# Second route's LayerNorm statistics moved into the attention stage, with one up-front reciprocal-root pass on GpSimd

A Trainium2 kernel in raw Bass, reviewed for correctness before it was run.

## The reference

~~~python
import numpy as np
import jax
import jax.numpy as jnp
def _softmax(x, axis=-1):
    return jax.nn.softmax(x, axis=axis)
def _gelu(x):
    return jax.nn.gelu(x, approximate=True)
def _silu(x):
    return jax.nn.silu(x)
def _sigmoid(x):
    return jax.nn.sigmoid(x)
def _layernorm(x, axis=-1, eps=1e-05):
    m = jnp.mean(x, axis=axis, keepdims=True)
    v = jnp.var(x, axis=axis, keepdims=True)
    return (x - m) / jnp.sqrt(v + eps)
def _scatter_add(tgt, idx, src, axis=0):
    return tgt.at[idx].add(src)
def _segment_sum(src, seg, n):
    return jax.ops.segment_sum(src, seg, n)
kernel_name = 'mk_macaron_d1_jaxref_r4_f59096'
def setup_inputs(seed: int=0):
    np.random.seed(seed)
    _w = jnp.asarray
    def _L0_attn_setup():
        import jax, jax.numpy as jnp
        import numpy as np
        B, S, D = (2, 512, 512)
        HQ = 16
        DH = D // HQ
        key = jax.random.key(seed)
        ks = jax.random.split(key, 9)
        sd = 1.0 / np.sqrt(D)
        return {'x': jax.random.normal(ks[0], (B, S, D), jnp.float32), 'Wq': jax.random.normal(ks[1], (D, D), jnp.float32) * sd, 'bq': jnp.zeros((D,), jnp.float32), 'Wk': jax.random.normal(ks[2], (D, DH), jnp.float32) * sd, 'bk': jnp.zeros((DH,), jnp.float32), 'Wv': jax.random.normal(ks[3], (D, DH), jnp.float32) * sd, 'bv': jnp.zeros((DH,), jnp.float32), 'Wo': jax.random.normal(ks[4], (D, D), jnp.float32) * sd, 'bo': jnp.zeros((D,), jnp.float32)}
    _L0_attn_in = _L0_attn_setup()
    def _L0_ffn_setup():
        import jax, jax.numpy as jnp
        import numpy as np
        TOPK = 6
        CAP = 256
        ROUTE_SCALE = 1.0
        key = jax.random.key(seed)
        k = jax.random.split(key, 6)
        B, T, C = (2, 512, 512)
        E, H, HS = (64, 64, 128)
        std = 0.01
        return {'x': jax.random.normal(k[0], (B, T, C), jnp.float32), 'w_gate': jax.random.normal(k[1], (C, E), jnp.float32) * std, 'w_shared_up': jax.random.normal(k[2], (C, 2 * HS), jnp.float32) * std, 'w_shared_down': jax.random.normal(k[3], (HS, C), jnp.float32) * std, 'w_up': jax.random.normal(k[4], (E, C, 2 * H), jnp.float32) * std, 'w_down': jax.random.normal(k[5], (E, H, C), jnp.float32) * std}
    _L0_ffn_in = _L0_ffn_setup()
    _d = {'L0_attn_x': _L0_attn_in['x'], 'L0_attn_Wq': _L0_attn_in['Wq'], 'L0_attn_bq': _L0_attn_in['bq'], 'L0_attn_Wk': _L0_attn_in['Wk'], 'L0_attn_bk': _L0_attn_in['bk'], 'L0_attn_Wv': _L0_attn_in['Wv'], 'L0_attn_bv': _L0_attn_in['bv'], 'L0_attn_Wo': _L0_attn_in['Wo'], 'L0_attn_bo': _L0_attn_in['bo'], 'L0_ffn_w_gate': _L0_ffn_in['w_gate'], 'L0_ffn_w_shared_up': _L0_ffn_in['w_shared_up'], 'L0_ffn_w_shared_down': _L0_ffn_in['w_shared_down'], 'L0_ffn_w_up': _L0_ffn_in['w_up'], 'L0_ffn_w_down': _L0_ffn_in['w_down']}
    _x0 = _d['L0_attn_x']
    _d['L0_attn_x'] = jax.random.normal(jax.random.fold_in(jax.random.key(seed), 1), (2, 2048, 512), dtype=_x0.dtype)
    del _x0
    return _d
def reference(L0_attn_x, L0_attn_Wq, L0_attn_bq, L0_attn_Wk, L0_attn_bk, L0_attn_Wv, L0_attn_bv, L0_attn_Wo, L0_attn_bo, L0_ffn_w_gate, L0_ffn_w_shared_up, L0_ffn_w_shared_down, L0_ffn_w_up, L0_ffn_w_down):
    def _L0_attn_ref(x, Wq, bq, Wk, bk, Wv, bv, Wo, bo):
        import jax, jax.numpy as jnp
        import numpy as np
        B, S, D = (2, 512, 512)
        HQ = 16
        DH = D // HQ
        b, s, d = x.shape
        scale = jnp.sqrt(jnp.asarray(DH, x.dtype))
        q = (x @ Wq + bq).reshape(b, s, HQ, DH).transpose(0, 2, 1, 3)
        k = x @ Wk + bk
        v = x @ Wv + bv
        scores = jnp.einsum('bhsd,btd->bhst', q, k) / scale
        attn = jax.nn.softmax(scores, axis=-1)
        out = jnp.einsum('bhst,btd->bhsd', attn, v)
        out = out.transpose(0, 2, 1, 3).reshape(b, s, HQ * DH)
        return out @ Wo + bo
    def _L0_ffn_ref(x, w_gate, w_shared_up, w_shared_down, w_up, w_down):
        import jax, jax.numpy as jnp
        import numpy as np
        TOPK = 6
        CAP = 256
        ROUTE_SCALE = 1.0
        B, T, C = x.shape
        E = w_gate.shape[1]
        x_flat = x.reshape(-1, C)
        N = x_flat.shape[0]
        su = x_flat @ w_shared_up
        y_s, g_s = jnp.split(su, 2, axis=-1)
        shared = jax.nn.silu(g_s) * y_s @ w_shared_down
        scores = jax.nn.sigmoid(x_flat @ w_gate)
        _, topk_idx = jax.lax.top_k(scores, TOPK)
        w = jnp.take_along_axis(scores, topk_idx, axis=-1)
        w = w / w.sum(-1, keepdims=True) * ROUTE_SCALE
        flat_e = topk_idx.reshape(-1)
        oh = jax.nn.one_hot(flat_e, E, dtype=jnp.int32)
        pos = jnp.take_along_axis(jnp.cumsum(oh, axis=0), flat_e[:, None], axis=1)[:, 0] - 1
        valid = pos < CAP
        pos_c = jnp.where(valid, pos, CAP - 1)
        token_ids = jnp.repeat(jnp.arange(N), TOPK)
        x_disp = jnp.zeros((E, CAP, C), x.dtype).at[flat_e, pos].set(x_flat[token_ids], mode='drop')
        up = jnp.einsum('ecd,edh->ech', x_disp, w_up)
        g_r, v_r = jnp.split(up, 2, axis=-1)
        h_r = jax.nn.silu(g_r) * v_r
        out_r = jnp.einsum('ech,ehd->ecd', h_r, w_down)
        y_ts = out_r[flat_e, pos_c]
        y_ts = jnp.where(valid[:, None], y_ts, 0.0)
        routed = (y_ts.reshape(N, TOPK, C) * w[:, :, None]).sum(axis=1)
        return (shared + routed).reshape(B, T, C)
    x = L0_attn_x
    x = x + 0.5 * _L0_ffn_ref(_layernorm(x, axis=-1), L0_ffn_w_gate, L0_ffn_w_shared_up, L0_ffn_w_shared_down, L0_ffn_w_up, L0_ffn_w_down)
    x = x + _L0_attn_ref(_layernorm(x, axis=-1), L0_attn_Wq, L0_attn_bq, L0_attn_Wk, L0_attn_bk, L0_attn_Wv, L0_attn_bv, L0_attn_Wo, L0_attn_bo)
    x = x + 0.5 * _L0_ffn_ref(_layernorm(x, axis=-1), L0_ffn_w_gate, L0_ffn_w_shared_up, L0_ffn_w_shared_down, L0_ffn_w_up, L0_ffn_w_down)
    return x
_drawn_inputs = setup_inputs
def setup_inputs(seed=0):
    import zlib
    import numpy as np
    out = dict(_drawn_inputs(seed))
    spreads = {'L0_attn_bq': (0.0, 0.8),
     'L0_attn_bk': (0.0, 0.8),
     'L0_attn_bv': (0.0, 0.1),
     'L0_attn_bo': (0.0, 0.1)}
    factors = {'L0_ffn_w_gate': 8.0,
     'L0_ffn_w_shared_up': 8.0,
     'L0_ffn_w_shared_down': 8.0,
     'L0_ffn_w_up': 8.0,
     'L0_ffn_w_down': 8.0}
    for name, (base, spread) in spreads.items():
        noise = np.random.default_rng([zlib.crc32(name.encode()), seed]).standard_normal(out[name].shape)
        drawn = base * np.exp(spread * noise) if base else spread * noise
        out[name] = jnp.asarray(drawn.astype(out[name].dtype))
    for name, factor in factors.items():
        out[name] = (out[name] * factor).astype(out[name].dtype)
    return out
~~~

## The kernel before

This version passed the check below.

Parts that the change does not touch are left out, as marked.

~~~python
from contextlib import ExitStack
import concourse.bass as bass
from concourse import mybir
F32 = mybir.dt.float32
F32R = mybir.dt.float32r
BF16 = mybir.dt.bfloat16
U32 = mybir.dt.uint32
ALU = mybir.AluOpType
ACT = mybir.ActivationFunctionType
X = mybir.AxisListType.X
P = 128
B, S, C = 2, 2048, 512
N = B * S
NT = N // P
CK = C // P
E, H, HS = 64, 64, 128
TOPK, CAP = 6, 256
EPS = 1e-5
ROW = C + E
HALVES = CAP // P
TURN = 4
NTURN = NT // TURN
DH, HQ = 32, 16
HG = 4
QT = 512
STEPS = S // P
CHUNKS = N // QT
GPC = HQ // HG
GROUPS = CHUNKS * GPC
A = 32
def begin(eng, *sems):
    for s in sems:
        eng.sem_inc(s, A)
class Memory:
    def __init__(self, nc, ctx, tag):
        self.nc, self.ctx, self.tag, self.made = nc, ctx, tag, []
    def sb(self, name, shape, dt=F32):
        return self.ctx.enter_context(self.nc.sbuf_tensor(f"{self.tag}_{name}", shape, dt))
    def ps(self, name, shape, dt=F32):
        return self.ctx.enter_context(self.nc.psum_tensor(f"{self.tag}_{name}", shape, dt))
    def sem(self, name):
        self.made.append(self.nc.alloc_semaphore(f"{self.tag}_{name}"))
# ... lines 43 to 48 left out
def setup(nc, ctx):
    m = Memory(nc, ctx, "c")
    k = {
        "ident": m.sb("ident", [P, P]),
        "tri": m.sb("tri", [P, P], BF16),
        "ones": m.sb("ones", [P, P], BF16),
        "ones32": m.sb("ones32", [P, 32]),
        "half": m.sb("half", [P, 1]),
        "expert": m.sb("expert", [P, E]),
        "place": m.sb("place", [P, CAP], BF16),
        "lane1": m.sb("lane1", [P, 1]),
        "beyond": m.sb("beyond", [P, 1]),
        "table": m.sb("table", [P, E, HALVES], U32),
        "pool_on": m.sem("pool_on"),
        "dve_on": m.sem("dve_on"),
        "sp_on": m.sem("sp_on"),
    }
    s_set = m.sem("set")
    with nc.Block() as block:
        @block.gpsimd
        def _(pool):
            begin(pool, s_set)
            pool.memset(k["ident"][:, :], 0.0).then_inc(s_set, 1)
            pool.memset(k["tri"][:, :], 1.0).then_inc(s_set, 1)
            pool.memset(k["ones"][:, :], 1.0).then_inc(s_set, 1)
            pool.memset(k["ones32"][:, :], 1.0).then_inc(s_set, 1)
            pool.memset(k["half"][:, :], -0.5).then_inc(s_set, 1)
            pool.iota(k["expert"][:, :], pattern=[[1, E]], base=0, channel_multiplier=0,
                      allow_small_or_imprecise_dtypes=True).then_inc(s_set, 1)
            pool.iota(k["place"][:, :], pattern=[[1, CAP]], base=0, channel_multiplier=0,
                      allow_small_or_imprecise_dtypes=True).then_inc(s_set, 1)
            pool.iota(k["lane1"][:, :], pattern=[[0, 1]], base=1, channel_multiplier=1,
                      allow_small_or_imprecise_dtypes=True).then_inc(s_set, 1)
            pool.iota(k["beyond"][:, :], pattern=[[0, 1]], base=N + 1, channel_multiplier=1,
                      allow_small_or_imprecise_dtypes=True).then_inc(s_set, 1)
            pool.wait_ge(s_set, A + 9)
            pool.sem_inc(k["pool_on"], 1)
            pool.affine_select(out=k["ident"][:, :], in_=k["ident"][:, :], compare_op=ALU.not_equal, fill=1.0,
                               base=0, pattern=[[-1, P]], channel_multiplier=1).then_inc(s_set, 1)
            pool.affine_select(out=k["tri"][:, :], in_=k["tri"][:, :], compare_op=ALU.is_gt, fill=0.0,
                               base=0, pattern=[[1, P]], channel_multiplier=-1).then_inc(s_set, 1)
            pool.wait_ge(s_set, A + 11)
            pool.sem_inc(k["pool_on"], 1)
    return k
def route(nc, tag, k, wts, x_d, xn_d, sums, copy_x, prep=None, later=None, kept=None, first=None):
    w_gate, w_su, w_sd = wts
    XB, RING, HOTS = 3, 4, 2 * TURN
    QT = TURN * P
    STEPS = 17
    x_view = x_d.rearrange("(i t p) c -> i p t c", t=TURN, p=P)
    row_view = xn_d[0:N, :].rearrange("(i t p) c -> i p t c", t=TURN, p=P)
    half_view = sums[1][0:N, :].rearrange("(i t p) c -> i p t c", t=TURN, p=P)
    with ExitStack() as ctx:
        m = Memory(nc, ctx, tag)
        wg = m.sb("wg", [P, CK, E])
        if kept is None:
            wsu = m.sb("wsu", [P, CK, 2 * HS])
            wsd = m.sb("wsd", [P, C])
        zero = m.sb("zero", [P, ROW])
        xt = [m.sb(f"xt{b}", [P, TURN, C]) for b in range(XB)]
        stats = m.sb("stats", [P, 2, TURN, 6])
        mv = m.sb("mv", [P, 3, TURN, 2])
        ve = m.sb("ve", [P, 2, TURN])
        rstd = m.sb("rstd", [P, 2, TURN])
        mean = m.sb("mean", [P, 2, TURN])
        shift = m.sb("shift", [P, 2, TURN])
        xn = m.sb("xn", [P, RING, TURN, ROW])
        xT = [m.sb(f"xT{b}", [P, CK, QT]) for b in range(2 if kept is None else 0)]
        sc = [m.sb(f"sc{b}", [P, TURN, E]) for b in range(3)]
        if kept is None:
            sg = m.sb("sg", [P, QT])
            gs = m.sb("gs", [P, QT])
            hs = m.sb("hs", [P, 2, QT])
            sh = [m.sb(f"sh{b}", [P, TURN, C]) for b in range(2)]
        v8 = m.sb("v8", [P, TURN, 8])
        i8 = m.sb("i8", [P, TURN, 8], U32)
        i8f = m.sb("i8f", [P, TURN, 8])
        eq = [m.sb(f"eq{b}", [P, TURN, TOPK, E], BF16) for b in range(2)]
        eqv = [m.sb(f"eqv{b}", [P, TURN, TOPK, 2, E], BF16) for b in range(2)]
# ... lines 128 to 191 left out
        with nc.Block() as block:
            @block.sync
            def _(sp):
                begin(sp, s_w, *s_x, s_x0, *s_so, s_row, s_nil)
                def load(i):
                    if i >= XB:
                        sp.wait_ge(s_xn, A + (i - XB + 1) * TURN)
                    sp.dma_start(xt[i % XB][:, :, :], x_view[i, :, :, :]).then_inc(s_x[i % XB], 16)
                for h, done in enumerate((s_x[0], s_x0)):
                    sp.dma_start(xt[0][:, 2 * h:2 * h + 2, :], x_view[0, :, 2 * h:2 * h + 2, :]).then_inc(done, 16)
                if kept is None:
                    sp.dma_start(wsu[:, :, :], w_su.rearrange("(k p) e -> p k e", p=P)).then_inc(s_w, 16)
# ... lines 204 to 208 left out
                sp.wait_ge(s_zero, A + 1)
                sp.dma_start(xn_d[N:N + P, :], zero[:, :]).then_inc(s_nil, 16)
                for part in sums:
                    sp.dma_start(part[N:N + P, :], zero[:, 0:C]).then_inc(s_nil, 16)
                for i in range(NTURN):
                    if comes(i + XB):
                        load(i + XB)
                    if copy_x:
                        own_rows = slice(i * QT, (i + 1) * QT)
                        sp.dma_start(sums[0][own_rows, :].rearrange("(p n) c -> p (n c)", p=P),
                                     x_d[own_rows, :].rearrange("(p n) c -> p (n c)", p=P)).then_inc(s_nil, 16)
                    if kept is None:
                        sp.wait_ge(s_sh, A + (i + 1) * TURN)
# ... lines 222 to 229 left out
                    sp.wait_ge(s_wd, A + i + 1)
                    sp.dma_start(row_view[i, :, :, :], xn[:, i % RING, :, :]).then_inc(s_row, 16)
                if prep:
                    begin(sp, prep["in"])
# ... lines 234 to 236 left out
                sp.wait_ge(s_row, A + 16 * NTURN)
                sp.wait_ge(s_nil, A + 16 * (3 + (NTURN if copy_x else 0)))
            @block.gpsimd
            def _(pool):
                begin(pool, s_rd, s_rs, s_eqp, s_zero)
                pool.memset(zero[:, :], 0.0).then_inc(s_zero, 1)
                def rsqrt(i, tiles):
                    own = slice(tiles[0], tiles[-1] + 1)
                    n = i + 1 if i or tiles[0] else 0
                    pool.wait_ge(s_ve, A + n + 1)
                    pool.sem_inc(k["pool_on"], 1)
                    pool.wait_ge(s_xn, A + (i - 1) * TURN)
                    pool.sem_inc(k["pool_on"], 1)
                    pool.tensor_tensor(rstd[:, i % 2, own], ve[:, i % 2, own],
                                       k["half"][:, :].to_broadcast([P, len(tiles)]), ALU.pow).then_inc(s_rd, 1)
                    pool.wait_ge(s_rd, A + 2 * n + 1)
                    pool.sem_inc(k["pool_on"], 1)
                    pool.tensor_tensor(mean[:, i % 2, own], mv[:, i % 3, own, 0], rstd[:, i % 2, own], ALU.mult
                                       ).then_inc(s_rd, 1)
                    pool.wait_ge(s_rd, A + 2 * n + 2)
                    pool.sem_inc(k["pool_on"], 1)
                    pool.tensor_scalar(shift[:, i % 2, own], mean[:, i % 2, own], -1.0, None, ALU.mult
                                       ).then_inc(s_rs, 1)
                def places(i):
                    own = slice(0, TURN // 2 if i == NTURN - 1 else TURN)
                    n = own.stop
                    pool.wait_ge(s_pc, A + i + 1)
                    pool.sem_inc(k["pool_on"], 1)
                    pool.wait_ge(s_pd, A + i)
                    pool.sem_inc(k["pool_on"], 1)
                    pool.tensor_tensor(eqp[:, own, :, :], eq[i % 2][:, own, :, :],
                                       count[:, own, :].unsqueeze(2).to_broadcast([P, n, TOPK, E]), ALU.mult
                                       ).then_inc(s_eqp, 1)
                for i in range(-2, NTURN + 1):
                    if comes(i - 1):
                        places(i - 1)
                    if i + 2 == 0:
                        rsqrt(0, range(2))
                        rsqrt(0, range(2, TURN))
                    elif comes(i + 2):
                        rsqrt(i + 2, range(TURN))
            @block.tensor
            def _(pe):
                begin(pe, s_tr, s_ug, s_uh, s_gt, s_dn, s_pos, s_oh)
                def transposes(i, j):
                    t = i * TURN + j
                    pe.wait_ge(s_xn, A + t + 1)
                    pe.wait_ge(s_xT, A + t - 1)
                    for c in range(CK):
# ... lines 286 to 319 left out
                def enter(i, j):
# ... lines 321 to 328 left out
                    ins.then_inc(s_oh, 1)
                pe.wait_ge(s_w, A + (3 if kept is None else 1) * 16)
                for i in range(-1, NTURN + 1):
                    if comes(i - 1):
# ... lines 333 to 344 left out
                for j in range(TURN):
                    enter(NTURN - 1, j)
                pe.wait_ge(s_tab, A + 2)
                for h in range(HALVES):
                    for e in range(2):
                        ins = pe.matmul(pP[:, h * E:(h + 1) * E], slots_f[:, h * P:(h + 1) * P],
                                        k["ident"][:, e * E:(e + 1) * E], start=e == 0, stop=e == 1)
                ins.then_inc(s_tab, 1)
            @block.scalar
            def _(act):
                begin(act, s_xn, s_xT, s_sg, s_sc, s_sh, s_pc, s_ev)
                def normalise(i, tiles):
                    act.wait_ge(s_rs, A + (i + 2 if i or tiles[0] else 1))
                    if i >= RING:
                        act.wait_ge(s_row, A + (i - RING + 1) * 16)
                        act.wait_ge(s_tr, A + (i - RING + 1) * TURN)
                    for j in tiles:
                        act.activation(xn[:, i % RING, j, 0:C], xt[i % XB][:, j, :], ACT.Identity,
                                       scale=rstd[:, i % 2, j:j + 1], bias=shift[:, i % 2, j:j + 1]).then_inc(s_xn, 1)
                def copy_T(i, j):
                    t = i * TURN + j
                    act.wait_ge(s_tr, A + t + 1)
                    if j == 0 and kept is None:
                        act.wait_ge(s_gt, A + i - 1)
                    act.activation(tile_T(i, j), pT[:, t % 2, :, :], ACT.Copy).then_inc(s_xT, 1)
                def copy_places(i):
                    act.wait_ge(s_pos, A + i + 1)
                    act.wait_ge(s_eqp, A + i)
                    act.activation(count[:, :, :], pP[:, 0:TURN * E].rearrange("p (j e) -> p j e", e=E), ACT.Copy
                                   ).then_inc(s_pc, 1)
                def valued(i):
# ... lines 376 to 391 left out
                def shared(i, j):
                    act.wait_ge(s_dn, A + i * TURN + (j + 1))
                    if j == 0:
                        act.wait_ge(s_so[i % 2], A + i // 2 * 16)
                    act.activation(sh[i % 2][:, j, :], pD[:, :], ACT.Copy, scale=0.5).then_inc(s_sh, 1)
                for i in range(-1, NTURN + 1):
                    if comes(i - 1):
# ... lines 399 to 418 left out
            def _(dve):
                begin(dve, s_mo, s_ag, s_ve, s_sel, s_gs, s_hs, s_mask, s_wd, s_pd, s_hot, s_eqd, s_tab)
                def moments(i, tiles):
                    dve.wait_ge(s_x[i % XB], A + (i // XB + 1) * 16)
                    dve.sem_inc(k["dve_on"], 1)
                    if i == 0 and tiles[0] > 0:
                        dve.wait_ge(s_x0, A + 16)
                        dve.sem_inc(k["dve_on"], 1)
                    for j in tiles:
                        dve.bn_stats(stats[:, i % 2, j, :], xt[i % XB][:, j, :]).then_inc(s_mo, 1)
                def variances(i, tiles):
                    for j in tiles:
                        dve.wait_ge(s_mo, A + i * TURN + (j + 1))
                        dve.sem_inc(k["dve_on"], 1)
                        dve.bn_aggr(mv[:, i % 3, j, :], stats[:, i % 2, j, :]).then_inc(s_ag, 1)
                    own = slice(tiles[0], tiles[-1] + 1)
                    dve.wait_ge(s_ag, A + i * TURN + (tiles[-1] + 1))
                    if i >= 2:
                        dve.wait_ge(s_rs, A + i)
# ... lines 438 to 441 left out
                def hidden(i):
                    dve.wait_ge(s_gs, A + i + 1)
                    dve.wait_ge(s_uh, A + i + 1)
                    dve.wait_ge(s_dn, A + (i - 1) * TURN)
                    dve.tensor_tensor(hs[:, i % 2, :], gs[:, :], pH[:, :], ALU.mult).then_inc(s_hs, 1)
                def select(i):
                    base = A + 1 + i * STEPS
# ... lines 449 to 452 left out
                    for j in range(TURN):
                        dve.wait_ge(s_sel, base + (j + 1))
                        dve.sem_inc(k["dve_on"], 1)
                        dve.max_index(i8[:, j, :], v8[:, j, :], sc[i % 3][:, j, :]).then_inc(s_sel, 1)
                    dve.tensor_reduce(wsum[:, :], v8[:, :, 0:TOPK], X, ALU.add).then_inc(s_sel, 1)
                    dve.wait_ge(s_sel, base + 8)
                    dve.tensor_copy(i8f[:, :, :], i8[:, :, :]).then_inc(s_sel, 1)
                    dve.wait_ge(s_sel, base + 10)
                    dve.wait_ge(s_eqp, A + i - 1)
                    dve.wait_ge(s_ev, A + i - 1)
# ... lines 463 to 467 left out
                    dve.reciprocal(wrec[:, :], wsum[:, :]).then_inc(s_sel, 1)
                    dve.wait_ge(s_sel, base + 11)
                    dve.tensor_tensor(three[:, :, :, :], picks[:, :, 0:TOPK // 2, :], picks[:, :, TOPK // 2:TOPK, :],
                                      ALU.add).then_inc(s_sel, 1)
                    dve.wait_ge(s_sel, base + 13)
                    dve.tensor_tensor(two[:, :, :], three[:, :, 0, :], three[:, :, 1, :], ALU.add).then_inc(s_sel, 1)
                    dve.wait_ge(s_sel, base + 14)
                    dve.wait_ge(s_pos, A + i)
                    dve.tensor_tensor(mask[:, :, :], two[:, :, :], three[:, :, 2, :], ALU.add).then_inc(s_mask, 1)
                    dve.wait_ge(s_mask, A + i + 1)
                    dve.tensor_tensor(own[:, :, :], sc[i % 3][:, :, :], mask[:, :, :], ALU.mult).then_inc(s_sel, 1)
                    with nc.allow_low_precision(reason="counts up to 32 are exact in bfloat16"):
                        dve.tensor_reduce(msum[:, :], mask[:, :, :].rearrange("p j e -> p e j"), X,
                                          ALU.add).then_inc(s_sel, 1)
                    dve.wait_ge(s_sel, base + 15)
                    dve.scalar_tensor_tensor(xn[:, i % RING, :, C:ROW], own[:, :, :], 0.5,
                                             wrec[:, :].unsqueeze(2).to_broadcast([P, TURN, E]), ALU.mult, ALU.mult
                                             ).then_inc(s_wd, 1)
                def place(i):
                    base = A + 1 + i * STEPS
                    dve.wait_ge(s_pos, A + i + 1)
                    dve.wait_ge(s_sel, base + 16)
                    dve.tensor_tensor(cum[:, :], cum[:, :], msum[:, :], ALU.add).then_inc(s_sel, 1)
                    if i < NTURN - 1:
                        dve.wait_ge(s_eqp, A + i + 1)
                        dve.tensor_reduce(pos[i % 2][:, :, :], eqp[:, :, :, :], X, ALU.add).then_inc(s_pd, 1)
                        return
                    own = slice(TURN // 2, TURN)
# ... lines 496 to 502 left out
                def last_places():
                    own = slice(TURN // 2, TURN)
                    dve.wait_ge(s_eqd, A + 1)
                    dve.tensor_reduce(pos[(NTURN - 1) % 2][:, own, :], eqp[:, own, :, :], X, ALU.add).then_inc(s_pd, 1)
                def one_hots(i, tiles):
                    dve.wait_ge(s_pd, A + i + (2 if i == NTURN - 1 and tiles[0] else 1))
                    for j in tiles:
                        t = i * TURN + j
                        if t >= HOTS:
                            dve.wait_ge(s_oh, A + t - HOTS + 1)
                        for q in range(TOPK):
                            ins = dve.tensor_scalar(hot[:, t % HOTS, q, :], k["place"][:, :], pos[i % 2][:, j, q:q + 1],
                                                    None, ALU.is_equal)
                        ins.then_inc(s_hot, 1)
                dve.memset(cum[:, :], 0.0).then_inc(s_sel, 1)
                for i in range(-2, NTURN + 1):
                    if i + 2 == 0:
                        for tiles in (range(2), range(2, TURN)):
                            moments(0, tiles)
                            variances(0, tiles)
                    elif comes(i + 2):
                        moments(i + 2, range(TURN))
                        variances(i + 2, range(TURN))
                    if comes(i - 1):
                        place(i - 1)
                        one_hots(i - 1, range(2))
                    if comes(i) and kept is None:
                        gated(i)
                        hidden(i)
# ... lines 532 to 535 left out
                    if comes(i):
                        select(i)
                dve.wait_ge(s_oh, A + NT)
                dve.tensor_copy(slots_f[0:E, :], pTab[0:E, 0:CAP]).then_inc(s_tab, 1)
                dve.tensor_scalar(slots_f[E:P, :], pTab[E:P, 0:CAP], float(P), None, ALU.mult).then_inc(s_tab, 1)
                dve.wait_ge(s_tab, A + 3)
                found = pP[:, 0:HALVES * E].rearrange("p (h e) -> p e h", h=HALVES)
# ... lines 543 to 557 left out
def experts(nc, tag, k, w_up, w_down, xn_d, sums, prep=None, kept=None, shared=None, first=None):
    PAIRS = E // 2
    Q = 2 * HALVES
    RING, AHEAD = 6, 4
    with ExitStack() as ctx:
# ... lines 563 to 566 left out
        W = len(wts)
        HERE = W if first else 0
# ... lines 569 to 590 left out
        UNITS = NT // HALVES if kept is not None else 0
# ... lines 592 to 894 left out
PREP_LOADS = 14
# ... lines 896 to 930 left out
def project(nc, tag, k, prep, q_d, kT, v_sb, sums, xb_d, ahead):
    RING, QB, ADDED, LEAD = 6, 4, 2, 4
    FIRST, SOME = 24, 4
    NORM, TRANS, SPLIT, BIAS, PROD, PARTS = 2, 3, 4, 4, 8, 9
# ... lines 935 to 937 left out
    with ExitStack() as ctx:
# ... lines 939 to 991 left out
        SLOTS = NT + PARTS
# ... lines 993 to 1212 left out
def attention(nc, tag, k, prep, wo, q_d, d_d, sums, xb_d, x_out):
    kT = prep["kT"]
    with ExitStack() as ctx:
# ... lines 1216 to 1228 left out
        BLOCKS = S // 512
        UNITS = HG * HG
        ITEMS = UNITS * BLOCKS
# ... lines 1232 to 1241 left out
        PROBS = 4
        HALF = HG * QT // 2
        PAIRS = STEPS // 2
        RING = 4
        AHEAD = 2 * HG * 2
        FIRST_BLOCKS = (11, 11, 11, 11, 10, 10)
        OUT_PAIRS = (4, 5, 6, 7)
        SUM_PAIR = 4
        SHIFT_PAIR = 5
        COPY_PAIR = 6
        RECIPROCAL_PAIR = 6
        LAST_SUMS = ((), (), (), (), (), (0, 1), (2, 3), (4,))
        MOVED = 3
        SPREAD = HG * QT // P
        wo_sb = m.sb("wo", [P, GPC, C])
        shift = m.sb("shift", [P, HG, HG, DH])
        whole = m.sb("whole", [P, UNITS])
        prob = [m.sb(f"prob{b}", [P, HG * QT]) for b in range(PROBS)]
        acc = [prep["acc"], [m.sb(f"acc1{n}", [P, HG * QT]) for n in range(2)]]
        pair = [m.sb(f"pair{b}", [P, HG * QT]) for b in range(MOVED)]
        o_new = m.sb("o_new", [P, QT])
        o_n = [m.sb(f"o_n{g}", [P, QT]) for g in range(GPC)]
        d_sb = m.sb("d", [P, QT])
        d_in = m.sb("d_in", [P, SPREAD])
        d_rec = m.sb("d_rec", [P, QT])
        xo = m.sb("xo", [P, HG, C])
        last_pair = [acc[1][0], acc[1][1], pair[0], pair[1], pair[2], acc[0][0], acc[0][1], pair[0]]
        pS = m.ps("pS", [P, 3, 512])
        pO = m.ps("pO", [P, QT])
        pM = m.ps("pM", [P, RING, 512])
        s_wo = m.sem("wo")
        s_xl = m.sem("xl")
        s_xs = m.sem("xs")
        s_init = m.sem("init")
        s_sc = m.sem("sc")
        s_ex = m.sem("ex")
        s_pv = m.sem("pv")
        s_pair = m.sem("pair")
        s_acc = [m.sems(f"acc{b}", 2) for b in range(2)]
        s_lsum = m.sem("lsum")
        s_dc = m.sem("dc")
        s_do = m.sem("do")
        s_di = m.sem("di")
        s_rec = m.sem("rec")
        s_ro = m.sem("ro")
        s_ri = m.sem("ri")
# ... lines 1288 to 1332 left out
        ITEMS_ALL = count_items()
        shift_of = {n: G for G, n in shift_at.items()}
        END = at_bank[GROUPS - 1, 0]
        def last_out(t):
            return pM[:, (END + t) % RING, :] if t < RING - 1 else pS[:, 0, :]
        pL = pM[:, (END + RING - 1) % RING, :]
        with nc.Block() as block:
            @block.sync
            def _(sp):
                begin(sp, s_wo, s_xl, s_xs, s_do, s_di, s_ro, s_ri)
                sp.dma_start(wo_sb[:, :, :], wo.rearrange("(g p) n -> p g n", p=P)).then_inc(s_wo, 16)
                xb_view = xb_d.rearrange("(c t p) n -> c p t n", t=HG, p=P)
                xo_view = x_out.rearrange("(c t p) n -> c p t n", t=HG, p=P)
                def load_x(c):
                    sp.dma_start(xo[:, :, :], xb_view[bass.ds(c, 1), :, :, :].rearrange("c p t n -> (c p) t n")
                                 ).then_inc(s_xl, 16)
                def store_x(c):
                    sp.wait_ge(s_mr, A + outputs_done[c])
                    sp.dma_start(xo_view[bass.ds(c, 1), :, :, :].rearrange("c p t n -> (c p) t n"), xo[:, :, :]
                                 ).then_inc(s_xs, 16)
                    sp.wait_ge(s_xs, A + 16 * (c + 1))
                def reciprocals(c, g):
                    G = GPC * c + g
                    sp.wait_ge(s_dc, A + G + 1)
                    for h in range(HG):
                        sp.dma_start(d_d[0, h:h + 1, :], d_sb[h * DH:h * DH + 1, :]).then_inc(s_do, 16)
                    sp.wait_ge(s_do, A + 64 * (G + 1))
                    sp.dma_start(d_in[:, :], d_d[0, :, :].rearrange("h (j k) -> (h j) k", k=SPREAD)
                                 ).then_inc(s_di, 16)
                    sp.wait_ge(s_rec, A + G + 1)
                    sp.dma_start(d_d[1, :, :].rearrange("h (j k) -> (h j) k", k=SPREAD), d_in[:, :]
                                 ).then_inc(s_ro, 16)
# ... lines 1365 to 1390 left out
                for t in range(HG):
                    sp.wait_ge(s_mr, A + ITEMS_ALL + (t + 1))
                    sp.dma_start(xo_view[CHUNKS - 1, :, t, :], xo[:, t, :]).then_inc(s_xs, 16)
                sp.wait_ge(s_xs, A + 16 * (CHUNKS - 1 + HG))
                for g in range(GPC):
                    sp.wait_ge(s_q[g], A + 48 * CHUNKS)
                sp.wait_ge(s_wo, A + 16)
            @block.gpsimd
            def _(pool):
                begin(pool, s_pair, s_on)
                def add_pair(c, g, n):
                    G = GPC * c + g
                    first = g == 0 and isinstance(c, int) and c == 0
                    last = isinstance(c, int) and c == CHUNKS - 1 and g == GPC - 1
                    for f in range(2):
                        pool.wait_ge(s_ex, A + G * (STEPS * HG) + (4 * (2 * n + 1) + 2 * (f + 1)))
                        pool.sem_inc(k["pool_on"], 1)
                        if f == 0 and n < 2:
                            pool.wait_ge(s_dc, A + (G - 1))
                            pool.sem_inc(k["pool_on"], 1)
                        if f == 0 and last and n >= 2 + MOVED:
                            if n == PAIRS - 1:
                                pool.wait_ge(s_lsum, A + 3)
                            else:
                                pool.wait_ge(s_dc, A + G)
                            pool.sem_inc(k["pool_on"], 1)
                        elif f == 0 and n >= 2 and not (first and n < 2 + MOVED):
# ... lines 1418 to 1429 left out
                def bring(c, g, n):
                    G = GPC * c + g
# ... lines 1432 to 1438 left out
                def normalise(c, g):
                    G = GPC * c + g
# ... lines 1441 to 1483 left out
            def _(pe):
# ... lines 1485 to 1547 left out
                def last_sums(n):
                    G = GROUPS - 1
# ... lines 1550 to 1554 left out
                def last_output(t, groups):
# ... lines 1556 to 1559 left out
                    if GPC - 1 in groups:
                        pe.wait_ge(s_lon, A + t + 1)
                    for g in groups:
                        ins = pe.matmul(last_out(t), o_n[g][:, t * P:(t + 1) * P], wo_sb[:, g, :], start=g == 0,
# ... lines 1564 to 1598 left out
                last_sums(6)
                first = tuple(range(GPC - 1))
                last_output(0, first)
                last_sums(7)
                last_output(1, first)
                last_output(2, first)
                last_output(0, (GPC - 1,))
                last_output(3, first)
                for t in range(1, HG):
                    last_output(t, (GPC - 1,))
            @block.vector
            def _(dve):
                begin(dve, s_mr, s_mx, s_shift, s_shd, s_dc, s_rec, s_oc, s_lrec, s_lon)
                def maxima(r, count, n):
                    unit, part = n // BLOCKS, n % BLOCKS
                    dve.wait_ge(s_mp, A + count + 1)
                    dve.tensor_reduce(mx[:, unit, part:part + 1], pM[:, r % RING, :], X, ALU.max).then_inc(s_mr, 1)
                def output(r, count, c, t):
                    dve.wait_ge(s_mp, A + count + 1)
                    dve.wait_ge(s_xl, A + 16 * (c + 1))
                    dve.tensor_tensor(xo[:, t, :], xo[:, t, :], pM[:, r % RING, :], ALU.add).then_inc(s_mr, 1)
                def make_shifts(G, done):
                    dve.wait_ge(s_mr, A + done)
                    dve.tensor_reduce(whole[:, :], mx[:, :, :], X, ALU.max, negate=True).then_inc(s_mx, 1)
                    dve.tensor_reduce(shift[:, :, :, 0].bitcast(F32R).rearrange("p t h -> p (t h)"), mx[:, :, :], X,
                                      ALU.max, negate=True).then_inc(s_mx, 1)
                    dve.wait_ge(s_mx, A + (G + 1) * 2)
                    dve.tensor_tensor(shift[:, :, :, 1].rearrange("p t h -> p (t h)"), whole[:, :],
                                      shift[:, :, :, 0].rearrange("p t h -> p (t h)"), ALU.subtract
                                      ).then_inc(s_shift, 1)
                def copy_shift(G, g, h):
                    if h == 0:
                        dve.wait_ge(s_x, A + G + 1)
                    dve.tensor_copy(qT[g][3 * DH:4 * DH, h, :], pM[h * DH:(h + 1) * DH, shift_at[G] % RING, :]
                                    ).then_inc(s_shd, 1)
                def copy_o(c, g):
                    dve.wait_ge(s_pv, A + (GPC * c + g + 1) * STEPS)
                    dve.tensor_copy(o_raw(g)[:, :], pO[:, :]).then_inc(s_oc, 1)
                def copy_d(r, count, G):
                    dve.wait_ge(s_mp, A + count + 1)
                    dve.wait_ge(s_do, A + 64 * G)
                    dve.tensor_copy(d_sb[:, :], pM[:, r % RING, :]).then_inc(s_dc, 1)
                    dve.wait_ge(s_dc, A + G + 1)
                    dve.sem_inc(s_mr, 1)
                def reciprocals(G):
                    dve.wait_ge(s_di, A + 16 * (G + 1))
                    dve.reciprocal(d_in[:, :], d_in[:, :]).then_inc(s_rec, 1)
                def phase(G, p):
                    r, count = at_bank[G, p], at_count[G, p]
# ... lines 1648 to 1663 left out
                    if p == RECIPROCAL_PAIR and G > 0:
                        reciprocals(G - 1)
                dve.memset(shift[:, :, :, :], 0.0).then_inc(s_init, 1)
                dve.wait_ge(s_init, 1)
                make_shifts(0, 0)
# ... lines 1669 to 1677 left out
                def last_quarter(t):
                    part = slice(t * P, (t + 1) * P)
                    dve.reciprocal(d_rec[:, part], pL[:, part]).then_inc(s_lrec, 1)
                    dve.wait_ge(s_lrec, A + t + 1)
                    if t == 0:
                        dve.wait_ge(s_pv, A + GROUPS * STEPS)
                    dve.tensor_tensor(o_n[GPC - 1][:, part], pO[:, part], d_rec[:, part], ALU.mult).then_inc(s_lon, 1)
                def last_added(t):
                    dve.wait_ge(s_mp, A + base + t + 1)
                    if t == 0:
                        dve.wait_ge(s_xl, A + 16 * CHUNKS)
                    dve.tensor_tensor(xo[:, t, :], xo[:, t, :], last_out(t), ALU.add).then_inc(s_mr, 1)
                for t in range(HG):
                    last_quarter(t)
                for t in range(HG):
                    last_added(t)
                dve.wait_ge(s_mr, A + base + HG)
def program(nc, x_in, wq, bq, wk, bk, wv, bv, wo, bo, w_gate, w_su, w_sd, w_up, w_down, out):
    with ExitStack() as ctx:
        xn_d = nc.dram_tensor("xn_rows", (N + P, ROW), F32).ap()
        sums = [[nc.dram_tensor(f"sum{n}{a}", (N + P, C), F32).ap() for a in range(2)] for n in range(2)]
        xb_d = nc.dram_tensor("x_rows", (N, C), F32).ap()
        q_d = nc.dram_tensor("q_parts", (CHUNKS * GPC * 2 * P, QT), F32).ap()
        d_d = nc.dram_tensor("d_parts", (2, HG, QT), F32).ap()
        x_rows = x_in.rearrange("b s c -> (b s) c")
        gates = (w_gate, w_su, w_sd)
        k = setup(nc, ctx)
        projections = (wq, bq, wk, bk, wv, bv, wo, bo)
        between = ctx.enter_context(ExitStack())
# ... lines 1707 to 1710 left out
        experts(nc, "experts0", k, w_up, w_down, xn_d, sums[0], prep)
        attention(nc, "attention", k, prep, wo, q_d, d_d, sums[0], xb_d, sums[1][0][0:N, :])
        between.close()
        last = Memory(nc, ctx, "last")
        kept = last.sb("kept", [P, NT // HALVES, CK, HALVES * P])
        between = ctx.enter_context(ExitStack())
        m = Memory(nc, between, "ahead")
        first = {
            "w": [(m.sb(f"wup{b}", [P, 2, CK, 2 * H]), m.sb(f"wdn{b}", [P, C])) for b in range(3)],
            "from": (w_up, w_down),
            "in": m.sem("w"),
        }
        route(nc, "route1", k, gates, sums[1][0][0:N, :], xn_d, sums[1], False, kept=kept, first=first)
        experts(nc, "experts1", k, w_up, w_down, xn_d, sums[1], kept=kept, shared=(w_su, w_sd), first=first)
        between.close()
        combine(nc, "combine", sums[1], kept, out)
_INS = ['L0_attn_x', 'L0_attn_Wq', 'L0_attn_bq', 'L0_attn_Wk', 'L0_attn_bk', 'L0_attn_Wv', 'L0_attn_bv', 'L0_attn_Wo', 'L0_attn_bo', 'L0_ffn_w_gate', 'L0_ffn_w_shared_up', 'L0_ffn_w_shared_down', 'L0_ffn_w_up', 'L0_ffn_w_down']
_OUTS = [((B, S, C), 'float32')]
def kernel(**inputs):
    import numpy as _np
    import concourse.bacc as _bacc
    from concourse import mybir as _mybir
    from concourse.bass_utils import run_bass_kernel_spmd as _run
    nc = _bacc.Bacc("TRN2", target_bir_lowering=False, num_devices=1)
    arrays, args = {}, []
    for name in _INS:
        a = _np.ascontiguousarray(inputs[name])
        arrays[f"in_{name}_dram"] = a
        args.append(nc.dram_tensor(f"in_{name}_dram", a.shape, _mybir.dt.from_np(a.dtype), kind="ExternalInput").ap())
    for i, (shape, dtype) in enumerate(_OUTS):
        dt = _mybir.dt.from_np(_np.dtype(dtype))
        args.append(nc.dram_tensor(f"out_{i}_dram", shape, dt, kind="ExternalOutput").ap())
# ... lines 1743 to 1747 left out
~~~

## The change

The second feed-forward's LayerNorm needs a mean and variance for each row that attention has just finished. The vector engine now takes `bn_stats`/`bn_aggr` of each `xo` tile while it is still in SBUF and keeps the 32 pairs in a shared table `k["mv"]`. With `known=True`, `route` skips its own moments. GpSimd turns the whole table into scale and shift once, and the scalar engine normalises each tile as soon as its rows arrive.

~~~diff
--- before.py
+++ after.py
@@ -58,8 +58,9 @@
         "place": m.sb("place", [P, CAP], BF16),
         "lane1": m.sb("lane1", [P, 1]),
         "beyond": m.sb("beyond", [P, 1]),
         "table": m.sb("table", [P, E, HALVES], U32),
+        "mv": m.sb("mv", [P, NT, 2]),
         "pool_on": m.sem("pool_on"),
         "dve_on": m.sem("dve_on"),
         "sp_on": m.sem("sp_on"),
     }
@@ -89,9 +90,9 @@
                                base=0, pattern=[[1, P]], channel_multiplier=-1).then_inc(s_set, 1)
             pool.wait_ge(s_set, A + 11)
             pool.sem_inc(k["pool_on"], 1)
     return k
-def route(nc, tag, k, wts, x_d, xn_d, sums, copy_x, prep=None, later=None, kept=None, first=None):
+def route(nc, tag, k, wts, x_d, xn_d, sums, copy_x, prep=None, later=None, kept=None, first=None, known=False):
     w_gate, w_su, w_sd = wts
     XB, RING, HOTS = 3, 4, 2 * TURN
     QT = TURN * P
     STEPS = 17
@@ -111,8 +112,12 @@
         ve = m.sb("ve", [P, 2, TURN])
         rstd = m.sb("rstd", [P, 2, TURN])
         mean = m.sb("mean", [P, 2, TURN])
         shift = m.sb("shift", [P, 2, TURN])
+        if known:
+            all_ve = m.sb("all_ve", [P, NT])
+            all_rstd = m.sb("all_rstd", [P, NT])
+            all_shift = m.sb("all_shift", [P, NT])
         xn = m.sb("xn", [P, RING, TURN, ROW])
         xT = [m.sb(f"xT{b}", [P, CK, QT]) for b in range(2 if kept is None else 0)]
         sc = [m.sb(f"sc{b}", [P, TURN, E]) for b in range(3)]
         if kept is None:
@@ -266,11 +271,27 @@
                     pool.sem_inc(k["pool_on"], 1)
                     pool.tensor_tensor(eqp[:, own, :, :], eq[i % 2][:, own, :, :],
                                        count[:, own, :].unsqueeze(2).to_broadcast([P, n, TOPK, E]), ALU.mult
                                        ).then_inc(s_eqp, 1)
+                def all_rsqrt():
+                    pool.tensor_scalar(all_ve[:, :], k["mv"][:, :, 1], EPS, None, ALU.add).then_inc(s_rd, 1)
+                    pool.wait_ge(s_rd, A + 1)
+                    pool.sem_inc(k["pool_on"], 1)
+                    pool.tensor_tensor(all_rstd[:, :], all_ve[:, :], k["half"][:, :].to_broadcast([P, NT]), ALU.pow
+                                       ).then_inc(s_rd, 1)
+                    pool.wait_ge(s_rd, A + 2)
+                    pool.sem_inc(k["pool_on"], 1)
+                    pool.tensor_tensor(all_ve[:, :], k["mv"][:, :, 0], all_rstd[:, :], ALU.mult).then_inc(s_rd, 1)
+                    pool.wait_ge(s_rd, A + 3)
+                    pool.sem_inc(k["pool_on"], 1)
+                    pool.tensor_scalar(all_shift[:, :], all_ve[:, :], -1.0, None, ALU.mult).then_inc(s_rs, 1)
+                if known:
+                    all_rsqrt()
                 for i in range(-2, NTURN + 1):
                     if comes(i - 1):
                         places(i - 1)
+                    if known:
+                        continue
                     if i + 2 == 0:
                         rsqrt(0, range(2))
                         rsqrt(0, range(2, TURN))
                     elif comes(i + 2):
@@ -353,15 +374,24 @@
             @block.scalar
             def _(act):
                 begin(act, s_xn, s_xT, s_sg, s_sc, s_sh, s_pc, s_ev)
                 def normalise(i, tiles):
-                    act.wait_ge(s_rs, A + (i + 2 if i or tiles[0] else 1))
+                    if known:
+                        act.wait_ge(s_rs, A + 1)
+                        act.wait_ge(s_x[i % XB], A + (i // XB + 1) * 16)
+                        if i == 0 and tiles[0] > 0:
+                            act.wait_ge(s_x0, A + 16)
+                    else:
+                        act.wait_ge(s_rs, A + (i + 2 if i or tiles[0] else 1))
                     if i >= RING:
                         act.wait_ge(s_row, A + (i - RING + 1) * 16)
                         act.wait_ge(s_tr, A + (i - RING + 1) * TURN)
                     for j in tiles:
-                        act.activation(xn[:, i % RING, j, 0:C], xt[i % XB][:, j, :], ACT.Identity,
-                                       scale=rstd[:, i % 2, j:j + 1], bias=shift[:, i % 2, j:j + 1]).then_inc(s_xn, 1)
+                        t = i * TURN + j
+                        scale = all_rstd[:, t:t + 1] if known else rstd[:, i % 2, j:j + 1]
+                        bias = all_shift[:, t:t + 1] if known else shift[:, i % 2, j:j + 1]
+                        act.activation(xn[:, i % RING, j, 0:C], xt[i % XB][:, j, :], ACT.Identity, scale=scale, bias=bias
+                                       ).then_inc(s_xn, 1)
                 def copy_T(i, j):
                     t = i * TURN + j
                     act.wait_ge(s_tr, A + t + 1)
                     if j == 0 and kept is None:
@@ -515,9 +545,11 @@
                                                     None, ALU.is_equal)
                         ins.then_inc(s_hot, 1)
                 dve.memset(cum[:, :], 0.0).then_inc(s_sel, 1)
                 for i in range(-2, NTURN + 1):
-                    if i + 2 == 0:
+                    if known:
+                        pass
+                    elif i + 2 == 0:
                         for tiles in (range(2), range(2, TURN)):
                             moments(0, tiles)
                             variances(0, tiles)
                     elif comes(i + 2):
@@ -1264,15 +1296,17 @@
         d_sb = m.sb("d", [P, QT])
         d_in = m.sb("d_in", [P, SPREAD])
         d_rec = m.sb("d_rec", [P, QT])
         xo = m.sb("xo", [P, HG, C])
+        xstats = m.sb("xstats", [P, 6])
         last_pair = [acc[1][0], acc[1][1], pair[0], pair[1], pair[2], acc[0][0], acc[0][1], pair[0]]
         pS = m.ps("pS", [P, 3, 512])
         pO = m.ps("pO", [P, QT])
         pM = m.ps("pM", [P, RING, 512])
         s_wo = m.sem("wo")
         s_xl = m.sem("xl")
         s_xs = m.sem("xs")
+        s_st = m.sem("st")
         s_init = m.sem("init")
         s_sc = m.sem("sc")
         s_ex = m.sem("ex")
         s_pv = m.sem("pv")
@@ -1343,8 +1377,10 @@
                 sp.dma_start(wo_sb[:, :, :], wo.rearrange("(g p) n -> p g n", p=P)).then_inc(s_wo, 16)
                 xb_view = xb_d.rearrange("(c t p) n -> c p t n", t=HG, p=P)
                 xo_view = x_out.rearrange("(c t p) n -> c p t n", t=HG, p=P)
                 def load_x(c):
+                    if c > 0:
+                        sp.wait_ge(s_st, A + 2 * HG * c)
                     sp.dma_start(xo[:, :, :], xb_view[bass.ds(c, 1), :, :, :].rearrange("c p t n -> (c p) t n")
                                  ).then_inc(s_xl, 16)
                 def store_x(c):
                     sp.wait_ge(s_mr, A + outputs_done[c])
@@ -1607,17 +1643,24 @@
                 for t in range(1, HG):
                     last_output(t, (GPC - 1,))
             @block.vector
             def _(dve):
-                begin(dve, s_mr, s_mx, s_shift, s_shd, s_dc, s_rec, s_oc, s_lrec, s_lon)
+                begin(dve, s_mr, s_st, s_mx, s_shift, s_shd, s_dc, s_rec, s_oc, s_lrec, s_lon)
                 def maxima(r, count, n):
                     unit, part = n // BLOCKS, n % BLOCKS
                     dve.wait_ge(s_mp, A + count + 1)
                     dve.tensor_reduce(mx[:, unit, part:part + 1], pM[:, r % RING, :], X, ALU.max).then_inc(s_mr, 1)
                 def output(r, count, c, t):
                     dve.wait_ge(s_mp, A + count + 1)
                     dve.wait_ge(s_xl, A + 16 * (c + 1))
                     dve.tensor_tensor(xo[:, t, :], xo[:, t, :], pM[:, r % RING, :], ALU.add).then_inc(s_mr, 1)
+                    dve.wait_ge(s_mr, A + count + 1)
+                    moments(c, t)
+                def moments(c, t):
+                    n = HG * c + t
+                    dve.bn_stats(xstats[:, :], xo[:, t, :]).then_inc(s_st, 1)
+                    dve.wait_ge(s_st, A + 2 * n + 1)
+                    dve.bn_aggr(k["mv"][:, n, :], xstats[:, :]).then_inc(s_st, 1)
                 def make_shifts(G, done):
                     dve.wait_ge(s_mr, A + done)
                     dve.tensor_reduce(whole[:, :], mx[:, :, :], X, ALU.max, negate=True).then_inc(s_mx, 1)
                     dve.tensor_reduce(shift[:, :, :, 0].bitcast(F32R).rearrange("p t h -> p (t h)"), mx[:, :, :], X,
@@ -1690,9 +1733,12 @@
                 for t in range(HG):
                     last_quarter(t)
                 for t in range(HG):
                     last_added(t)
-                dve.wait_ge(s_mr, A + base + HG)
+                for t in range(HG):
+                    dve.wait_ge(s_mr, A + base + t + 1)
+                    moments(CHUNKS - 1, t)
+                dve.wait_ge(s_st, A + 2 * NT)
 def program(nc, x_in, wq, bq, wk, bk, wv, bv, wo, bo, w_gate, w_su, w_sd, w_up, w_down, out):
     with ExitStack() as ctx:
         xn_d = nc.dram_tensor("xn_rows", (N + P, ROW), F32).ap()
         sums = [[nc.dram_tensor(f"sum{n}{a}", (N + P, C), F32).ap() for a in range(2)] for n in range(2)]
@@ -1719,9 +1765,10 @@
             "w": [(m.sb(f"wup{b}", [P, 2, CK, 2 * H]), m.sb(f"wdn{b}", [P, C])) for b in range(3)],
             "from": (w_up, w_down),
             "in": m.sem("w"),
         }
-        route(nc, "route1", k, gates, sums[1][0][0:N, :], xn_d, sums[1], False, kept=kept, first=first)
+        route(nc, "route1", k, gates, sums[1][0][0:N, :], xn_d, sums[1], False, kept=kept, first=first,
+              known=True)
         experts(nc, "experts1", k, w_up, w_down, xn_d, sums[1], kept=kept, shared=(w_su, w_sd), first=first)
         between.close()
         combine(nc, "combine", sums[1], kept, out)
 _INS = ['L0_attn_x', 'L0_attn_Wq', 'L0_attn_bq', 'L0_attn_Wk', 'L0_attn_bk', 'L0_attn_Wv', 'L0_attn_bv', 'L0_attn_Wo', 'L0_attn_bo', 'L0_ffn_w_gate', 'L0_ffn_w_shared_up', 'L0_ffn_w_shared_down', 'L0_ffn_w_up', 'L0_ffn_w_down']
~~~

## The check

The check is the build for the chip, then a run in the instruction-level simulator with its race detector on. The run must end, and the outputs must be finite and agree with the reference within bounds. The ways it can end:

A. it passes
B. a data race: two accesses to the same memory (SBUF, PSUM or DRAM) that nothing orders, a PSUM bank conflict among them
C. a semaphore race: a wait that different increments can meet, or an increment or clear that is not ordered with a wait and can change what the wait sees
D. deadlock or hang: instructions wait on each other for ever, whether the build finds the cycle, the simulator stops, or the run times out
E. NaN or inf turns up in an output or on the way
F. wrong values: finite, but they differ from the reference by more than the check allows
G. a read of memory that was never written or still holds another tile's data, or an access out of bounds
H. the build refuses the kernel: no space, an operand or instruction that the hardware rules do not allow, or a check of the builder such as low-precision accumulation
I. the chip stops the program with an error

## The review, before the run

**`xstats`, the place that deserves the least trust.** It is one `[P, 6]` buffer that all 32 tiles reuse.
- Read after write is ordered by `dve.wait_ge(s_st, A + 2 * n + 1)`.
- In `output`, the next `bn_stats` follows `dve.wait_ge(s_mr, A + count + 1)`. That increment comes from an add issued after the previous `bn_aggr`, so in-order completion also covers the write after read.
- In the closing loop all four `last_added` calls come before any `moments`. The `s_mr` waits there say nothing about the previous `bn_aggr`. For t = 1..3, `bn_stats` overwrites `xstats` with only DVE program order behind the read.
- An in-order engine reads the earlier operand first. The stale-data hazard in the Trainium skill's VectorE page concerns a read after a write. This fails only if the race detector also demands a semaphore for a same-engine write after read.

**`xo`.** The add is followed by a wait on its own `s_mr` before `bn_stats` reads. `s_mp` and `s_mr` share the same item count: `copy_d` adds its `s_mr` by hand, and the tail uses one `base` for both. So `A + count + 1` is exactly this add.
- The reload is held by `sp.wait_ge(s_st, A + 2 * HG * c)`, which is 8 increments per earlier chunk. The final stores and `bn_stats` only read together.
- No cycle appears. After the fourth add of a chunk, DVE reaches the moments without waiting on SP.

**`s_st` counts.** There are 28 tiles in `output` and 4 in the tail, two increments each, 64 in all. The last wait is `A + 2 * NT` = A + 64. Only DVE increments it, in tile order. The dropped `A + base + HG` wait is repeated by the loop at t = 3.

**`k["mv"]`.** Column `HG * c + t` covers rows `(c t p)`, and route reads `i * TURN + j` of `(i t p)`. Both are four tiles of 128 rows, so they agree. All 32 columns are written. DVE waits for the last before its block ends, and GpSimd reads in a later block.

**`all_rsqrt`.** The three `s_rd` increments match waits A+1 and A+2 and A+3. Reuse of `all_ve` comes after the wait for the `pow` that read it. One `s_rs` increment meets the scalar engine's `A + 1`. The skipped `rsqrt` and `variances` were the other visible users of these semaphores.

**`xt`.** The scalar engine now waits on `s_x[i % XB]` itself. For the second half of tile group 0 it also waits on `s_x0`. The old `s_rs` formula shows that group 0 is called in two halves. Load i+3 still waits for `s_xn`, which follows the scalar engine's own wait, so later increments cannot meet an earlier wait.

**Ordering that `s_rs` used to carry.**
- `sc[i % 3]`: before scoring turn i, the scalar engine has done `copy_places(i - 2)`. That depends on PE's position matmul and, as its use of `mask` implies, on DVE's mask i-2, which follows every read of `sc` in select i-3.
- `xn[:, i % RING, :, C:ROW]`: the write is still behind `s_row`, through `normalise`, `s_xn`, PE, `s_sc` and `select`.
- `eq`, `eqp`, `count`, `mask` and `hot` keep explicit waits. The body of `valued` is not shown.

**Instruction form.** In route every wait before `bn_stats` or `bn_aggr` is followed by `dve.sem_inc(k["dve_on"], 1)`; the new code omits it. Other DVE instructions take waits directly, so this looks like a preference and not a rule, but it is not proved.

**Space.** In route1 `kept` is 64 KiB, `first` 18 KiB, `xn` 36 KiB, `xt` 24 KiB, `hot` about 24 KiB, and `eq` plus `eqv` 18 KiB. With the smaller buffers the estimate lies a little above 200 KiB of roughly 208 KiB usable. The change adds 256 bytes everywhere, 384 in route1 and 24 in attention. Route's unused `stats`, `mv` and `ve` remain allocated. It probably fits, but the margin is thin.

**Numerics.** The statistics come from the same fp32 values that are stored, with the same eps and `pow`.

Chances: A 0.62, B 0.16, C 0.02, D 0.03, E 0.01, F 0.02, G 0.01, H 0.12, I 0.01.

Forecast: A.

## The result

The version failed with a data race.

~~~text
RaceCondition: Single-core race (core 0)
WRITE(attention_xstats) without proper synchronization with prior op READ(attention_xstats) which is DVE instruction #3228, but this WRITE is only synchronized with DVE instructions through #3227.
Prior Instruction I-34778 : DVE BNStatsAggregate wait:S[attention_st]>=89 out=[dt.float32@c_mv_set+56:[[64, 128], [1, 2]]] in=[dt.float32@attention_xstats_set:[[6, 128], [1, 6]]]  update:S[attention_st]++1
Current Instruction I-34780 : DVE BNStats wait:S[attention_mr]>=2077 out=[dt.float32@attention_xstats_set:[[6, 128], [1, 6]]] in=[dt.float32@attention_xo_set+512:[[2048, 128], [1, 512]]]  update:S[attention_st]++1
~~~

## The repair

A later version passed the same check. Against the failing version:

~~~diff
--- before.py
+++ after.py
@@ -1648,21 +1648,23 @@
                 def maxima(r, count, n):
                     unit, part = n // BLOCKS, n % BLOCKS
                     dve.wait_ge(s_mp, A + count + 1)
                     dve.tensor_reduce(mx[:, unit, part:part + 1], pM[:, r % RING, :], X, ALU.max).then_inc(s_mr, 1)
                 def output(r, count, c, t):
                     dve.wait_ge(s_mp, A + count + 1)
                     dve.wait_ge(s_xl, A + 16 * (c + 1))
                     dve.tensor_tensor(xo[:, t, :], xo[:, t, :], pM[:, r % RING, :], ALU.add).then_inc(s_mr, 1)
                     dve.wait_ge(s_mr, A + count + 1)
+                    dve.sem_inc(k["dve_on"], 1)
                     moments(c, t)
                 def moments(c, t):
                     n = HG * c + t
+                    dve.wait_ge(s_st, A + 2 * n)
                     dve.bn_stats(xstats[:, :], xo[:, t, :]).then_inc(s_st, 1)
                     dve.wait_ge(s_st, A + 2 * n + 1)
                     dve.bn_aggr(k["mv"][:, n, :], xstats[:, :]).then_inc(s_st, 1)
                 def make_shifts(G, done):
                     dve.wait_ge(s_mr, A + done)
                     dve.tensor_reduce(whole[:, :], mx[:, :, :], X, ALU.max, negate=True).then_inc(s_mx, 1)
                     dve.tensor_reduce(shift[:, :, :, 0].bitcast(F32R).rearrange("p t h -> p (t h)"), mx[:, :, :], X,
                                       ALU.max, negate=True).then_inc(s_mx, 1)
                     dve.wait_ge(s_mx, A + (G + 1) * 2)
@@ -1730,18 +1732,19 @@
                     if t == 0:
                         dve.wait_ge(s_xl, A + 16 * CHUNKS)
                     dve.tensor_tensor(xo[:, t, :], xo[:, t, :], last_out(t), ALU.add).then_inc(s_mr, 1)
                 for t in range(HG):
                     last_quarter(t)
                 for t in range(HG):
                     last_added(t)
                 for t in range(HG):
                     dve.wait_ge(s_mr, A + base + t + 1)
+                    dve.sem_inc(k["dve_on"], 1)
                     moments(CHUNKS - 1, t)
                 dve.wait_ge(s_st, A + 2 * NT)
 def program(nc, x_in, wq, bq, wk, bk, wv, bv, wo, bo, w_gate, w_su, w_sd, w_up, w_down, out):
     with ExitStack() as ctx:
         xn_d = nc.dram_tensor("xn_rows", (N + P, ROW), F32).ap()
         sums = [[nc.dram_tensor(f"sum{n}{a}", (N + P, C), F32).ap() for a in range(2)] for n in range(2)]
         xb_d = nc.dram_tensor("x_rows", (N, C), F32).ap()
         q_d = nc.dram_tensor("q_parts", (CHUNKS * GPC * 2 * P, QT), F32).ap()
         d_d = nc.dram_tensor("d_parts", (2, HG, QT), F32).ap()
~~~

## Which parts matter

Each of these was run through the same check:

- only the part of the repair at lines 1657 to 1657 (from `moments(c, t)`) of the failing version: failed with a data race, as before
- only the part of the repair at lines 1660 to 1660 (from `dve.bn_stats(xstats[:, :], xo[:, t, :]).then_inc(s_st, 1)`) of the failing version: passed the check
- only the part of the repair at lines 1739 to 1739 (from `moments(CHUNKS - 1, t)`) of the failing version: failed with a data race, as before

## Why

`xstats` is a single `[P, 6]` buffer. For every tile, `bn_stats` writes it and `bn_aggr` reads it. The fault is a same-engine write after read: the next tile's `bn_stats` overwrites the buffer, and no semaphore wait shows that the previous tile's `bn_aggr` has finished.

The message pins the trip.
- With A = 32, the prior instruction's `S[attention_st]>=89` is `A + 2 * n + 1` with n = 28. Its output offset of 56 is 2 × 28. N / QT gives 8 chunks, so n = 28 is chunk 7, t = 0, the first trip of the closing loop.
- The current instruction reads `xo` at offset 512, which is t = 1, so it is the `bn_stats` of tile 29. Its wait of 2077 is `A + base + t + 1`, which makes `base` 2043.

The order of DVE instructions there is:
1. The four `last_added` adds are issued, each incrementing `s_mr`.
2. `bn_stats` of tile 28 writes `xstats`.
3. `bn_aggr` of tile 28 waits for that write on `s_st` and reads `xstats`. The message calls it #3228.
4. `bn_stats` of tile 29 waits on `s_mr` only and writes `xstats`.

The `s_mr` wait in step 4 proves an add from step 1, which is older than both statistics instructions. The newest DVE completion that has been waited for is the one `bn_aggr` itself waited for, the `bn_stats` of tile 28. That fits "synchronized with DVE instructions through #3227". The read in #3228 is one instruction beyond it. Trips t = 2 and t = 3 have the same shape, but only the first race was reported.

The 28 calls from `output` escape because add and statistics alternate there. `dve.wait_ge(s_mr, A + count + 1)` waits for an add issued after the previous `bn_aggr`, so it covers that read too. The first closing trip escapes the same way, because its add follows the `bn_aggr` of tile 27. The report's first hit at tile 29 agrees with this.

The line that removes the fault is `dve.wait_ge(s_st, A + 2 * n)`, placed before `bn_stats` in `moments`. Tiles 0 to n − 1 contribute two increments each, so this value is reached exactly when the `bn_aggr` of tile n − 1 has completed. At n = 0 it is the starting value A and holds at once. The run with only this part passed. It supplies the missing order by a semaphore and does not hide the accesses from the checker.

The two added `dve.sem_inc(k["dve_on"], 1)` lines are not what removes the fault. Each was run alone and still failed with a data race. The run with the `s_st` wait alone shows that the check does not need them.

Placing the wait only in the closing loop should be enough, by the argument above; this was not run. Giving each tile its own `xstats` slot would also remove the reuse; this was not run. What the two `sem_inc` lines are meant to achieve is not settled by the evidence.

## On a chip

Harm on a chip is not shown and looks unlikely. The Trainium skill's page "VectorE: DVE Perf Modes" measures stale data only for a read after a write between adjacent DVE instructions, and "TensorE: Matmul & The Clock Gate" describes the VectorE queue as strict FIFO, so the older six-element read starts first. No page measures a write after read between two DVE instructions, so this rests on inference.

## The review in hindsight

The review found the fault and chose another letter. It named `xstats` as the place of least trust, and said that the closing loop's `s_mr` waits "say nothing about the previous `bn_aggr`". It named t = 1..3 as the unordered trips. It was also right that the adds inside `output` cover the other trips.

The condition it set was right: "This fails only if the race detector also demands a semaphore for a same-engine write after read." What went wrong was the weight given to it. The review leaned on "An in-order engine reads the earlier operand first", took program order as likely to be enough for the check, and gave B only 0.16. That was an argument about the chip. The check asks whether something orders the two accesses.

No printed line states the detector's rule for this case. The code still gave a hint. It does not trust program order for a read after a write between neighbouring DVE instructions: `dve.wait_ge(s_st, A + 2 * n + 1)` stands between `bn_stats` and the very next `bn_aggr`. Everywhere else that the review traced `xstats`, it found a completed wait covering the reuse. A single place without one, in a check with a race detector, deserved the forecast. The space and `sem_inc` doubts, which shared weight with it, were not the failure.

## What to carry to other kernels

When a scratch buffer is reused by one engine, look for a wait that proves the last reader has completed. The race detector flagged a DVE write after a DVE read that had only program order behind it. A wait proves nothing about a reader if the increment that meets it comes from an instruction issued before that reader on the same engine. Check that the increment is the reader's own or follows from its completion; a later DMA on the same queue need not show that, and a `sem_inc` with no wait or explicit drain before it does not. When a closing loop batches work that the main loop interleaves, recount this, because the main loop's cover can vanish.
